# A change to a kernel

A Trainium2 kernel in raw Bass. Each change is traced through the code before it is run; then its result is given, and at the end why.

## The inputs

From the reference program:

~~~python
kernel_name = 'mk_flamingo_gated_d2_seqx_r8_ba0e2f'
~~~

The reference program's inputs, by name, type and shape:

~~~text
x: float32 [8, 56, 128]
ctx_1024: float32 [8, 1500, 128]
g_xattn: float32 [2]
g_ffn: float32 [2]
L0_ffn_w_q: float32 [128, 1024]
L0_ffn_keys: float32 [8, 32, 2, 64]
L0_ffn_w_down: float32 [8192, 128]
L0_ffn_w_up: float32 [8192, 128]
L1_xattn_Wq: float32 [128, 128]
L1_xattn_bq: float32 [128]
L1_xattn_Wk: float32 [128, 128]
L1_xattn_bk: float32 [128]
L1_xattn_Wv: float32 [128, 128]
L1_xattn_bv: float32 [128]
L1_xattn_Wo: float32 [128, 128]
L1_xattn_bo: float32 [128]
L1_ffn_W_router: float32 [128, 8]
L1_ffn_b_router: float32 [8]
L1_ffn_W1: float32 [8, 128, 512]
L1_ffn_b1: float32 [8, 512]
L1_ffn_W2: float32 [8, 512, 128]
L1_ffn_b2: float32 [8, 128]
~~~

## The kernel

This version passes the check below. Parts that the changes do not touch are left out, as marked.

~~~python
from contextlib import ExitStack
import concourse.bass as bass
from concourse import mybir
ALU = mybir.AluOpType
ACT = mybir.ActivationFunctionType
AX_X = mybir.AxisListType.X
F32 = mybir.dt.float32
BF16 = mybir.dt.bfloat16
I32 = mybir.dt.int32
U32 = mybir.dt.uint32
P = 128
BIG = 1.0e20
EPS = 1.0e-5
def view(ap, dims, offset=0):
    return bass.AP(tensor=ap.tensor, offset=ap.offset + offset, ap=[list(ap.ap[0])] + dims)
def build_gated_layers(nc, x, ctx_in, g_xattn, g_ffn, w_q, keys, w_tab, Wq, bq, Wk, bk, Wv, bv, Wo, bo,
                       W_router, b_router, W1, b1, W2, b2, out, stage=9):
    NB, NJ, D = x.shape
    NI = ctx_in.shape[1]
    TOK = NB * NJ
    LB = P // NB
    C = 100
    NS = NI // C
    assert NS * C == NI and NS < LB and D == P
    BS = LB * (NJ + NS - 2)
    STEPS = NJ + NS - 1
    PADJ = NS - 1
    JW = NJ + PADJ
    SLOT = C + 1
    PIECE = 500
    NPIECE = NI // PIECE
    SPP = PIECE // C
    TB = 5
    NTB = STEPS // TB
    assert NTB * TB == STEPS
    RING = 4
    DT_STEPS = PIECE // C
    JQ = NS * D + 3 * NS * NJ
    NHK, NK = keys.shape[0], keys.shape[1]
    FOLD = w_q.shape[1]
    NH = 16
# ... lines 42 to 53 stand in the diff
        def sb(name, shape, dt=F32):
            return ctx.enter_context(nc.sbuf_tensor(name, shape, dt))
        def sem(name):
            return ctx.enter_context(nc.semaphore(name))
        banks = ctx.enter_context(nc.psum_tensor("banks", [P, 8, 512], F32))
        ps = [banks[:, i, :] for i in range(8)]
        ctxT = sb("ctxT", [P, NB * NI])
        N_DIST, N_NAT, N_JUMP, N_R = NB * BS + P, RING * NS * D, NJ * C, (STEPS + 1) * SLOT
        arena = sb("arena", [P, N_DIST + N_NAT + N_JUMP + N_R])
# ... lines 63 to 66 left out
        R = arena[:, o_R:]
        N_B = TB * C
        work = sb("work", [P, 10 * N_B + TB * SLOT])
# ... lines 70 to 74 left out
        def later(rows, n, dt=F32):
            nonlocal taken
            words = n if dt == F32 else -(-n // 2)
            ap = work[0:rows, taken:taken + words]
            taken += words
            assert taken <= 10 * N_B + TB * SLOT
            return ap if dt == F32 else ap.bitcast(dt)
        twice1 = sb("twice1", [P, C])
        sq = jump[0:C, 0:NS * D]
        absum = jump[0:C, NS * D:NS * D + 2 * NS * NJ].rearrange("c (a n) -> c a n", a=2)
        dtmp = jump[0:C, NS * D + 2 * NS * NJ:NS * D + 3 * NS * NJ]
        aa = sb("aa", [C, NB, NS])
# ... lines 87 to 96 stand in the diff
        ones = sb("ones", [P, P])
        blk = sb("blk", [P, P])
        first = sb("first", [P, NB])
# ... lines 100 to 104 left out
        rowc2 = sb("rowc2", [C, NS])
        acc = sb("acc", [P, NJ])
        e_last = sb("e_last", [P, 1])
# ... lines 108 to 114 stand in the diff
        Am = work[0:C, o_am:o_am + 3 * NB // 2 * NJ].rearrange("c (a n) -> c a n", a=3)
        g4 = sb("g4", [P, 4])
        gt = sb("gt", [P, 4])
        x_tok = sb("x_tok", [TT, 4, D])
# ... lines 119 to 128 left out
        keyn = R[0:2 * NK, o_fold + FOLD:o_fold + 2 * FOLD].rearrange("k (c f) -> k c f", f=P)
# ... lines 130 to 141 left out
        vals = arena[:, o_nat:o_nat + NCH * NB * VW + 32]
        o_att = o_nat + NCH * NB * VW + 32
        Pt = arena[:, o_att:o_att + 2 * HQ].rearrange("p (r n) -> p r n", r=2)
# ... lines 145 to 148 left out
        Wq_sb, Wv_sb = later(P, D), later(P, D)
        WoAB = later(P, 2 * D).rearrange("p (a d) -> p a d", a=2)
        bvAB = sb("bvAB", [P, 2])
        cols = sb("cols", [P, 3])
        hm = sb("hm", [P, 2])
        QS = later(P, 3 * 2 * TOK, BF16).rearrange("p (x n) -> p x n", x=3)
        mx3 = sb("mx3", [2 * NJ, 2, NH // 2, NPIECE])
# ... lines 156 to 170 stand in the diff
        W2s = arena[:, NE * F:2 * NE * F].rearrange("p (u d) -> p u d", d=D)
        assert 2 * NE * F <= N_DIST
# ... lines 173 to 210 left out
        s_dtc = sem("distances_by_lane_copied")
# ... lines 212 to 217 left out
        s_desk = sem("jumps_deskewed")
# ... lines 219 to 229 left out
        s_tabs = sem("attention_tables_step")
        s_lane32 = sem("row_of_quarter_ready")
        s_et = sem("expert_tables_step")
        s_wk = sem("key_weights_loaded")
# ... lines 234 to 240 stand in the diff
        s_qs = sem("queries_split")
        s_qd = sem("query_parts_stored")
        s_qp = sem("query_parts_laid")
        s_one = sem("ones_rows_ready")
        s_keyz = sem("key_tiles_zeroed")
# ... lines 246 to 262 left out
        s_w = sem("attention_weights_loaded")
# ... lines 264 to 267 left out
        s_kp = sem("keys_projected")
        s_kev = sem("keys_evacuated")
# ... lines 270 to 277 left out
        s_pv = sem("values_weighted")
        s_oc = sem("head_sums_copied")
        s_den = sem("denominators_spread")
        s_ob = sem("heads_normalized")
# ... lines 282 to 299 left out
        def _(sp):
            sp.dma_start(x_tok[:, :, :], x.rearrange("b j d -> (b j) d").rearrange("(t p) d -> p t d", t=4)
                         ).then_inc(s_x, 16)
            for b in range(NB):
                if b >= RING:
                    sp.wait_ge(s_ct, NPIECE * (b - RING + 1))
                    sp.wait_ge(s_sq, b - RING + 1)
                sp.dma_start(nat[:, b % RING, :, :], ctx_in[b].rearrange("(s c) d -> c s d", c=C)
                             ).then_inc(s_nat[b], 16)
            sp.dma_start(Wk_sb[:, :], Wk[:, :]).then_inc(s_wk, 16)
            for i, src in enumerate((bq, bk, bo)):
                sp.dma_start(cols[:, i:i + 1], src.rearrange("(d a) -> d a", a=1)).then_inc(s_wk, 16)
            for b in range(RING):
                sp.wait_ge(s_ct, NPIECE * (b + RING + 1))
                sp.wait_ge(s_sq, b + RING + 1)
                sp.dma_start(nat[:, b, :, :], ctx_in[b].rearrange("(s c) d -> c s d", c=C)
                             ).then_inc(s_nat2[b], 16)
            sp.wait_ge(s_dt, NTB * TB // DT_STEPS)
# ... lines 318 to 322 left out
            for s in range(LB):
                sp.dma_start(view(jump[s:P - LB + s + 1:LB, :], [[1, NJ * C]]).rearrange("p (j c) -> p j c", c=C),
                             view(R[s:P - LB + s + 1:LB, :], [[SLOT, NJ], [1, C]], s * SLOT + 1)
                             ).then_inc(s_desk, 16)
            sp.wait_ge(s_keyz, 1)
            sp.dma_start(wq_sb[:, :], w_q[:, :]).then_inc(s_keys, 16)
            kv = keys.rearrange("(m a) k p f -> a p k m f", a=2)
            for a in range(2):
# ... lines 331 to 347 stand in the diff
                             ).then_inc(s_w, 16)
            sp.dma_start(Wr[:, :], W_router[:, :]).then_inc(s_w, 16)
            sp.dma_start(brB[:, :], bass.AP(tensor=b_router.tensor, offset=0, ap=[[0, TT], [1, NE]])
                         ).then_inc(s_w, 16)
            sp.dma_start(b2s[:, :], b2.rearrange("e d -> d e"), allow_slow_non_contiguous=True).then_inc(s_w, 16)
            sp.dma_start(b1s[:, :], b1.rearrange("e (c p) -> p (e c)", p=P), allow_slow_non_contiguous=True
                         ).then_inc(s_w, 16)
            def load_key_parts(b):
                for c, (kx, _) in enumerate(PRODUCTS):
# ... lines 357 to 364 stand in the diff
            sp.wait_ge(s_qs, 1)
            sp.dma_start(query_parts.rearrange("x p n -> p x n"), QS).then_inc(s_qd, 16)
            sp.wait_ge(s_qd, 16)
            for c, (_, qx) in enumerate(PRODUCTS):
                sp.dma_start(QP[2 * DH * c:2 * DH * (c + 1), :, :, :].rearrange("r m b n -> r m (b n)"),
                             query_parts[qx].rearrange("(m r) n -> r m n", r=2 * DH)).then_inc(s_qp, 16)
# ... lines 371 to 373 left out
            for b in range(2, NB):
                sp.wait_ge(s_s2, NCH * (b - 1))
# ... lines 376 to 381 left out
        def _(pool):
            n = 0
            def done(ins):
                nonlocal n
                n += 1
                ins.then_inc(s_pool, 1)
# ... lines 388 to 396 left out
            done(nc.gpsimd.affine_select(out=ident[:, :], in_=ident[:, :], compare_op=ALU.not_equal, fill=1.0,
                                         base=0, pattern=[[-1, P]], channel_multiplier=1))
            done(nc.gpsimd.affine_select(out=first[:, :], in_=first[:, :], compare_op=ALU.not_equal, fill=1.0,
                                         base=0, pattern=[[-LB, NB]], channel_multiplier=1))
            bv_ = blk[:, :].rearrange("p (b s) -> p b s", s=LB)
            done(nc.gpsimd.affine_select(out=bv_, in_=bv_, compare_op=ALU.is_ge, fill=0.0,
                                         base=0, pattern=[[-LB, NB], [0, LB]], channel_multiplier=1))
            pool.wait_ge(s_pool, n)
            nc.gpsimd.affine_select(out=bv_, in_=bv_, compare_op=ALU.is_ge, fill=0.0,
                                    base=LB - 1, pattern=[[LB, NB], [0, LB]], channel_multiplier=-1
                                    ).then_inc(s_const, 1)
            pool.wait_ge(s_bbe, 1)
            for b in range(NB):
# ... lines 410 to 412 left out
                nc.gpsimd.tensor_tensor(
                    absum[:, b % 2, :].rearrange("c (s j) -> c s j", j=NJ),
                    aa[:, b, :].unsqueeze(2).broadcast_to([C, NS, NJ]),
                    bbB[:, b * NJ:(b + 1) * NJ].unsqueeze(1).broadcast_to([C, NS, NJ]), ALU.add).then_inc(s_ab, 1)
            pool.wait_ge(s_const, 3)
            three = lambda a: a.rearrange("p (t c) -> p t c", c=C)
            def where_to(k):
                pool.wait_ge(s_sgn, k + 1)
                nc.gpsimd.tensor_tensor(three(wk[k % 2][2][:, :]), view(twice1[:, :], [[0, TB], [1, C]]),
                                        three(wk[k % 2][0][:, :]), ALU.add).then_inc(s_where, 1)
            for k in range(NTB):
# ... lines 424 to 429 left out
                nc.gpsimd.tensor_tensor(three(wk[k % 2][0][:, :]), R_slot(t, TB, 1, C), R_slot(t, TB, 0, C),
                                        ALU.subtract).then_inc(s_jin, 1)
                nc.gpsimd.tensor_tensor(
# ... lines 433 to 486 stand in the diff
            for t in range(4):
                pool.wait_ge(s_idx, 1)
                for h in range(NHK):
                    c = t * NHK + h
# ... lines 491 to 497 stand in the diff
            pool.wait_ge(s_one, 1)
            nc.gpsimd.iota(eiota[:, :, :], [[0, 4], [1, NE]], base=-NE, channel_multiplier=0,
# ... lines 500 to 502 left out
            nc.gpsimd.affine_select(out=sele, in_=sele, compare_op=ALU.not_equal, fill=1.0, base=0,
                                    pattern=[[-1, NE], [0, P]], channel_multiplier=1).then_inc(s_et, 1)
        @block.scalar
        def _(act):
# ... lines 507 to 513 left out
            nc.scalar.activation(xT[:, :], ps[0][:, 0:TOK], ACT.Copy).then_inc(s_xTe, 1)
            act.wait_ge(s_var, 1)
            act.wait_ge(s_const, 3)
            nc.scalar.activation(rstd[:, :], ps[0][:, 0:TOK], ACT.Sqrt, bias=epsc[:, 0:1]).then_inc(s_std, 1)
# ... lines 518 to 522 left out
            for b in range(NB):
# ... lines 524 to 528 left out
                for n in range(NPIECE - 1):
                    act.wait_ge(s_ct, NPIECE * b + n + 1)
                    nc.scalar.activation(ctxT[:, b * NI + n * PIECE:b * NI + (n + 1) * PIECE],
                                         ps[1 + n][:, 0:PIECE], ACT.Copy).then_inc(s_ctA, 1)
# ... lines 533 to 535 left out
            def lane_distances(q):
# ... lines 537 to 539 left out
                nc.scalar.activation(dts[:, (q % 2) * PIECE:(q % 2 + 1) * PIECE], ps[q % 2][:, 0:PIECE],
                                     ACT.Copy).then_inc(s_dtc, 1)
            lane_distances(0)
            lane_distances(1)
            for k in range(NTB):
# ... lines 545 to 550 left out
                nc.scalar.activation(h[:, :], h[:, :], ACT.Relu).then_inc(s_sgn, 1)
                act.wait_ge(s_jin, 2 * k + 2)
# ... lines 553 to 572 stand in the diff
            nc.scalar.activation(keyT[:, :], ps[7], ACT.Copy).then_inc(s_foldc, 1)
            for half in range(2):
                act.wait_ge(s_ex, half + 1)
                for par in range(2):
                    nc.scalar.activation(U[64 * par:64 * par + NJ, 2 * half:2 * half + 2, :],
                                         ps[6 + half][64 * par:64 * par + NJ, 0:2 * D].rearrange(
                                             "p (t d) -> p t d", d=D), ACT.Copy).then_inc(s_u, 1)
                if half == 0:
                    act.wait_ge(s_fold, 1)
                    nc.scalar.activation(fold[:, :], ps[1], ACT.Copy).then_inc(s_fold_sb, 1)
            def deviation(k):
                act.wait_ge(s_var, k + 1)
                nc.scalar.activation(rstd[:, :], ps[0][:, 0:TOK], ACT.Sqrt, bias=epsc[:, 0:1]).then_inc(s_std, 1)
            deviation(1)
            act.wait_ge(s_xnk, 1)
# ... lines 588 to 594 stand in the diff
                        act.wait_ge(s_vp, n + 1)
# ... lines 596 to 607 stand in the diff
                nc.scalar.activation(hcol[:, t, :], hcol[:, t, :], ACT.Gelu).then_inc(s_gelu, 1)
            if stage >= 3:
                deviation(2)
                def maxima_rows(b):
# ... lines 612 to 623 stand in the diff
                    for c in range(NCH):
                        g = b * NCH + c
                        rows = min(P, NI - c * P)
                        act.wait_ge(s_s2, g + 1)
                        if g >= 2:
                            act.wait_ge(s_pv, g - 1)
                        nc.scalar.activation(
                            Pt[0:rows, g % 2, :].rearrange("p (a n) -> p a n", a=2),
                            banks[0:rows, 2 + 2 * (g % 2):4 + 2 * (g % 2), 0:HQ // 2], ACT.Exp,
# ... lines 633 to 639 stand in the diff
                deviation(3)
                act.wait_ge(s_lgd, 1)
                nc.scalar.activation(rs[:, 5, :], rs[:, 4, :], ACT.Exp).then_inc(s_lge, 1)
                act.wait_ge(s_wtT, 1)
                nc.scalar.activation(wT, ps[2][0:NE, 0:TOK], ACT.Copy).then_inc(s_wtc, 1)
# ... lines 645 to 651 left out
                for e in range(NE):
# ... lines 653 to 657 left out
                    nc.scalar.activation(wBs[:, e % 2, :], ps[3 + e % 2][:, 0:TOK], ACT.Copy).then_inc(s_wbc, 1)
# ... lines 659 to 664 left out
        def _(ve):
            n = 0
            def link(ins):
                nonlocal n
                n += 1
                ins.then_inc(s_dve, 1)
                ve.wait_ge(s_dve, n)
# ... lines 672 to 684 left out
            nc.vector.tensor_copy(l32[:, :], lane_i[:, :]).then_inc(s_lane32, 1)
# ... lines 686 to 715 left out
            def d2_of(b):
# ... lines 717 to 720 left out
                for part, (lo, hi) in enumerate(((0, 8), (8, NS))):
                    bank = ps[4 + 2 * (b % 2) + part]
# ... lines 723 to 736 left out
            def memory_layer():
# ... lines 738 to 752 left out
                nc.vector.tensor_scalar(idx[:, :], idxf[:, :, :].rearrange("p t h -> p (t h)"),
                                        float(NK * NK + NK), None, ALU.add).then_inc(s_idx, 1)
# ... lines 755 to 757 left out
                def down(t):
# ... lines 759 to 761 left out
                    nc.vector.tensor_reduce(hcol[:, t, :], pr, AX_X, ALU.add).then_inc(s_hcol, 1)
# ... lines 763 to 777 left out
                nc.vector.scalar_tensor_tensor(out=xT[:, :], in0=ps[0][:, 0:TOK], scalar=gt[:, 2:3],
                                               in1=xT[:, :], op0=ALU.mult, op1=ALU.add).then_inc(s_xr, 1)
                ve.wait_ge(s_xr, 2)
            def attention_layer():
# ... lines 782 to 790 left out
                nc.vector.tensor_tensor(QS[:, 2, :], Qm, QS[:, 1, :], ALU.subtract).then_inc(s_qs, 1)
                def reduce_scores(b, u):
                    k = b * UNITS + u
                    ve.wait_ge(s_s1, k + 1)
                    nc.vector.tensor_reduce(mx3[:, b % 2, u // NPIECE, u % NPIECE:u % NPIECE + 1],
                                            ps[k % 2][0:2 * NJ, 0:PIECE], AX_X, ALU.max).then_inc(s_mx, 1)
                def split_maxima(b):
                    ve.wait_ge(s_mx, UNITS * (b + 1))
                    if b >= 1:
                        ve.wait_ge(s_nmt, b)
                    link(nc.vector.tensor_reduce(nmx[:, :], mx3[:, b % 2, :, :], AX_X, ALU.max))
                    link(nc.vector.tensor_scalar(nmx[:, :], nmx[:, :], -1.0, None, ALU.mult))
                    for i in range(3):
                        link(nc.vector.tensor_copy(npart[:, :, i], nmx[:, :]))
                        if i < 2:
                            link(nc.vector.tensor_tensor(nmx[:, :], nmx[:, :], npart[:, :, i], ALU.subtract))
                    nc.vector.memset(pad0[:, :], 0.0).then_inc(s_np, 1)
# ... lines 808 to 825 stand in the diff
                                            bvAB[:, :].unsqueeze(2).broadcast_to([P, 2, NJ]), ALU.add
                                            ).then_inc(s_ob, 1)
                for u in range(UNITS):
# ... lines 829 to 841 left out
                nc.vector.scalar_tensor_tensor(out=xT[:, :], in0=xc[:, :], scalar=gt[:, 1:2], in1=xT[:, :],
                                               op0=ALU.mult, op1=ALU.add).then_inc(s_xr, 1)
                ve.wait_ge(s_xr, 3)
            def expert_layer():
# ... lines 846 to 861 left out
                nc.vector.tensor_tensor(rs[:, 4, :], rs[:, 1, :], rs[:, 0, :], ALU.subtract).then_inc(s_lgd, 1)
# ... lines 863 to 867 left out
                nc.vector.tensor_tensor(e4(4), e4(1), wide(rs[:, 7, :]), ALU.mult).then_inc(s_rw, 1)
                for e in range(NE):
                    ve.wait_ge(s_yu, F // P * (e + 1))
                    ve.wait_ge(s_wbc, e + 1)
                    dst = xsq if e == 0 else xc
                    ins = nc.vector.scalar_tensor_tensor(
                        out=dst[:, :], in0=ps[7 if e % 2 else 0][:, 0:TOK], scalar=b2s[:, e:e + 1],
                        in1=wBs[:, e % 2, :], op0=ALU.add, op1=ALU.mult)
                    ins.then_inc(s_yc, 1)
# ... lines 877 to 949 left out
            def path_starts(i):
                half, s = i // NS, i % NS
# ... lines 952 to 958 left out
            for i in range(2 * NS):
                half, s = i // NS, i % NS
# ... lines 961 to 995 left out
        def _(pe):
# ... lines 997 to 1012 left out
            def dots(b):
                pe.wait_ge(s_ctA, (NPIECE - 1) * (b + 1))
# ... lines 1015 to 1017 left out
                for s in range(NS):
                    bank, o = (ps[4 + 2 * (b % 2)], s) if s < 8 else (ps[5 + 2 * (b % 2)], s - 8)
# ... lines 1020 to 1023 left out
            for b in range(NB):
                pe.wait_ge(s_nat[b], 16)
                for n in range(NPIECE):
                    if b >= 1:
                        if n < NPIECE - 1:
                            pe.wait_ge(s_ctA, (NPIECE - 1) * (b - 1) + n + 1)
# ... lines 1030 to 1040 left out
            for q in range(STEPS // DT_STEPS):
                if q >= 2:
                    pe.wait_ge(s_dtc, q - 1)
                for i in range(DT_STEPS):
                    t = q * DT_STEPS + i
# ... lines 1046 to 1069 stand in the diff
            pe.wait_ge(s_keys, 16 * 5)
            pe.wait_ge(s_kev, NKP)
            for c in range(8):
# ... lines 1073 to 1078 left out
            for half in range(2):
                pe.wait_ge(s_pm, half + 1)
                for i in range(NB // 2):
                    b = half * NB // 2 + i
                    pe.wait_ge(s_nat2[b], 16)
                    par, pair = b % 2, i // 2
                    for s in range(NS):
                        rows = nat[:, b, s, :] if b < RING else \
# ... lines 1087 to 1102 left out
            if stage >= 2:
                layernorm_sums(1)
                pe.wait_ge(s_xn, 2)
                for t in range(4):
                    last = nc.tensor.transpose(ps[4][0:TT, t * D:(t + 1) * D], xnT[:, t * TT:(t + 1) * TT],
                                               ident[:, :])
                last.then_inc(s_xnk, 1)
                pe.wait_ge(s_fold_sb, 1)
                for t in range(4):
# ... lines 1112 to 1118 stand in the diff
                            n = b * (NCH // 4) + i
                            if n >= 2:
                                pe.wait_ge(s_vc, n - 1)
                            for k in range(4):
                                c = 4 * i + k
                                rows = min(P, NI - c * P)
# ... lines 1125 to 1132 left out
            if stage >= 3:
                pe.wait_ge(s_xr, 2)
                layernorm_sums(2)
                pe.wait_ge(s_xn, 3)
# ... lines 1137 to 1143 stand in the diff
                        pe.wait_ge(s_kpl[b % 2], 16 * len(PRODUCTS) * (b // 2 + 1))
                    if k >= 2:
                        pe.wait_ge(s_mx, k - 1)
                    nc.tensor.matmul(ps[k % 2][0:2 * NJ, 0:PIECE],
                                     QP[0:NPR, u // NPIECE, b, :],
                                     KP[0:NPR, b % 2, u // NPIECE, (u % NPIECE) * PIECE:(u % NPIECE + 1) * PIECE],
                                     start=True, stop=True).then_inc(s_s1, 1)
                def maxima_to_rows(b):
                    pe.wait_ge(s_np, b + 1)
                    if b >= 2:
                        pe.wait_ge(s_ob, b - 1)
# ... lines 1155 to 1158 left out
                def weigh_values(g):
                    b, c = g // NCH, g % NCH
                    rows = min(P, NI - c * P)
# ... lines 1162 to 1173 stand in the diff
                for u in range(UNITS):
                    row_scores(0, u)
                maxima_to_rows(0)
                for b in range(NB):
                    pe.wait_ge(s_nmc, b + 1)
                    for c in range(NCH):
                        g = b * NCH + c
# ... lines 1181 to 1187 stand in the diff
                                                    KP[0:NPR + 3, b % 2, m, c * P:c * P + rows],
                                                    QP[0:NPR + 3, m, b, :], start=True, stop=True)
# ... lines 1190 to 1209 stand in the diff
                                            start=(half == 0), stop=(half == 1))
                last.then_inc(s_wo, 1)
# ... lines 1212 to 1279 left out
~~~

## The check

Each version is built for the chip and then run in the instruction-level simulator with its race detector on. The run must end, and the outputs must be finite and agree with the reference within bounds. A version can fail by a data race, a semaphore race, a deadlock, NaN or inf, wrong values, a read of memory that it has not written, or a refusal by the build. The simulator fills memory that was never written with NaN and refuses most reads of bytes that still belong to an earlier tile. The race detector takes semaphore waits and drains, with what follows from them, as order. Queue order serves between TensorE's matmuls and transposes, except in the row-tile case below; on another engine it does not order a compute instruction's write after an earlier compute instruction's read, whatever the distance. It also counts as data races, when nothing orders them, two engines on one PSUM bank and 32-partition quadrant, reads included; two matmuls from different row tiles of one tiling mode into one bank and quadrant; and two Pool instructions in which different Q7 cores both read or both write the same 16 partitions, the cores being counted from each operand's start partition. A wait on an engine's compute instruction covers its earlier compute instructions. Most reads of SBUF or PSUM bytes last written under another tensor's name are refused, padding included.

## Change 1, to the kernel above

~~~diff
--- before.py
+++ after.py
@@ -42,12 +42,19 @@
     DH = D // NH
     HQ = NH * NJ
     NCH = -(-NI // P)
-    VW = 6 * (3 * DH + 1)
+    VT, VTW = NH // 2, 2 * DH + 1
+    VW = VT * VTW
     UNITS = NH // 2 * NPIECE
     PRODUCTS = ((0, 0), (0, 1), (0, 2), (1, 0), (1, 1), (2, 0))
     NPR = len(PRODUCTS) * 2 * DH
-    NKP = NB * NPIECE
-    MAXROW_AT = 9
+    KPIECE = 375
+    KPB = NI // KPIECE
+    NKP = NB * KPB
+    EARLY = 12
+    assert KPIECE * KPB == NI and 2 * (NKP - EARLY) <= NJ - 1
+    BESIDE = [3, 3, 3, 2, 2, 2, 2, 2, 2, 3, 0, 0]
+    MAXROW_AT = 10
+    assert sum(BESIDE) == UNITS and len(BESIDE) == NCH
     NE, F = W1.shape[0], W1.shape[2]
     TT = TOK // 4
     with ExitStack() as ctx:
@@ -87,10 +94,10 @@
         bbB = jump[0:C, JQ:JQ + TOK]
         ident = sb("ident", [P, P])
         Wk_sb = sb("Wk_sb", [P, D])
-        assert (NB - RING) * NS * D + 2 * PIECE <= N_DIST
         o_kf = (NB - RING) * NS * D
-        kf = arena[:, o_kf:o_kf + 2 * PIECE].rearrange("p (r i) -> p r i", r=2)
-        kq = work[:, 2 * N_B:5 * N_B].bitcast(BF16).rearrange("p (r x i) -> p r x i", r=2, x=3)
+        assert o_kf + 3 * KPIECE <= N_DIST and 6 * KPIECE <= 5 * N_B
+        kf = arena[:, o_kf:o_kf + 3 * KPIECE].rearrange("p (r i) -> p r i", r=3)
+        kq = work[:, 2 * N_B:2 * N_B + 6 * KPIECE].bitcast(BF16).rearrange("p (r x i) -> p r x i", r=4, x=3)
         key_parts = nc.dram_tensor("key_parts", (NB, 3, P, NI), BF16, kind="Internal").ap()
         query_parts = nc.dram_tensor("query_parts", (3, P, 2 * TOK), BF16, kind="Internal").ap()
         meanw = sb("meanw", [P, P])
@@ -108,7 +115,7 @@
         hops = sb("hops", [P, 2, STEPS + 1])
         shf = sb("shf", [P, STEPS + 1])
         zt = mring[:, 0:NB * (NJ + 1)].rearrange("p (b j) -> p b j", b=NB)
-        EB = work[0:C, 6 * N_B:6 * N_B + NB * (NJ + 1)].rearrange("c (b j) -> c b j", b=NB)
+        EB = work[0:C, 7 * N_B:7 * N_B + NB * (NJ + 1)].rearrange("c (b j) -> c b j", b=NB)
         Pm = R[0:C, 0:NS * NB // 2 * NJ].rearrange("c (s n) -> c s n", s=NS)
         U = work[:, 8 * N_B:8 * N_B + NB // 2 * D].rearrange("p (t d) -> p t d", d=D)
         o_am = 8 * N_B + NB // 2 * D
@@ -156,15 +163,15 @@
         nmx = sb("nmx", [2 * NJ, NH // 2])
         npart = sb("npart", [2 * NJ, NH // 2, 3], BF16)
         identb = later(P, P, BF16)
-        Osb = arena[:, o_att + 6 * HQ:o_att + 6 * HQ + 6 * NJ]
-        assert o_att + 6 * HQ + 6 * NJ <= N_DIST + N_NAT + N_JUMP + N_R
-        num = later(P, 6 * NJ)
+        Osb = arena[:, o_att + 6 * HQ:o_att + 6 * HQ + 4 * NJ].rearrange("p (a m q) -> p a m q", a=2, m=2)
+        assert o_att + 6 * HQ + 4 * NJ <= N_DIST + N_NAT + N_JUMP + N_R
+        num = later(P, 4 * NJ).rearrange("p (i a q) -> p i a q", i=2, a=2)
         OAB = QS.rearrange("p x n -> p (x n)").bitcast(F32)[:, 0:2 * TOK].rearrange("p (a n) -> p a n", a=2)
         nd = later(P, 4 * NJ).rearrange("p (a n) -> p a n", a=2)
-        mk = sb("mk", [P, 6])
-        mku = sb("mku", [P, 2])
+        mk = sb("mk", [P, 2])
+        mku = sb("mku", [P, 1])
         sel = later(P, P)
-        mk2 = sb("mk2", [P, 6])
+        mk2 = sb("mk2", [P, 1])
         l32 = sb("l32", [P, 1])
         maxrows = ps[7].bitcast(BF16)[NPR:NPR + 3, 0:HQ].rearrange("p (m n) -> p m n", m=NH // 2)
         W1s = arena[:, 0:NE * F].rearrange("p (e f) -> p e f", e=NE)
@@ -234,7 +241,7 @@
         s_kr = sem("first_key_part_taken")
         s_k2 = sem("second_key_part_ready")
         s_ks = sem("keys_split")
-        s_kd = [sem("key_parts_stored_even"), sem("key_parts_stored_odd")]
+        s_kd = [sem(f"key_parts_stored{r}") for r in range(4)]
         s_kpl = [sem("key_parts_loaded_even"), sem("key_parts_loaded_odd")]
         s_am = sem("path_starts_ready")
         s_amu = sem("path_starts_used")
@@ -331,17 +338,11 @@
                 for p in range(2):
                     sp.dma_start(keyn[NK * a:NK * (a + 1), 4 * p:4 * p + 4, 64 * a:64 * a + 64], kv[a, p]
                                  ).then_inc(s_keys, 16)
-            for n in range(NKP):
-                sp.wait_ge(s_ks, n + 1)
-                i = n % NPIECE
-                sp.dma_start(key_parts[n // NPIECE, :, :, i * PIECE:(i + 1) * PIECE].rearrange("x p i -> p x i"),
-                             kq[:, n % 2, :, :]).then_inc(s_kd[n % 2], 16)
             sp.wait_ge(s_wz, 1)
             for dst, src in ((Wq_sb, Wq), (Wv_sb, Wv)):
                 sp.dma_start(dst, src[:, :]).then_inc(s_w, 16)
-            G = 3 * DH
-            for g in range(6):
-                r = min(G, D - G * g)
+            r = G = 2 * DH
+            for g in range(VT):
                 q, half = 32 * (g % 4), g // 4
                 sp.dma_start(WoAB[q:q + r, half, :], Wo[G * g:G * g + r, :]).then_inc(s_w, 16)
                 sp.dma_start(bvAB[q:q + r, half:half + 1], bv[G * g:G * g + r].rearrange("(d a) -> d a", a=1)
@@ -357,8 +358,8 @@
                     sp.dma_start(KP[2 * DH * c:2 * DH * (c + 1), b % 2, :, :],
                                  key_parts[b, kx].rearrange("(m r) i -> r m i", r=2 * DH)
                                  ).then_inc(s_kpl[b % 2], 16)
-            for par in range(2):
-                sp.wait_ge(s_kd[par], 16 * NKP // 2)
+            for r in range(4):
+                sp.wait_ge(s_kd[r], 16 * NKP // 4)
             sp.wait_ge(s_vc, NCH // 4 * NB)
             for b in range(2):
                 load_key_parts(b)
@@ -433,54 +434,44 @@
                     three(wk[k % 2][1][:, :]), R_slot(t + 1, TB, 0, C),
                     three(mring[:, (k % 2) * TB * C:(k % 2 + 1) * TB * C]), ALU.subtract).then_inc(s_jin, 1)
             where_to(NTB - 1)
-            pool.wait_ge(s_desk, 16 * LB)
-            nc.gpsimd.memset(keyn, 0.0).then_inc(s_keyz, 1)
-            for n in range(NKP):
-                pool.wait_ge(s_kev, n + 1)
-                nc.gpsimd.tensor_tensor(kf[:, n % 2, :], kf[:, n % 2, :], kq[:, n % 2, 0, :], ALU.subtract
-                                        ).then_inc(s_kr, 1)
-                pool.wait_ge(s_k2, n + 1)
-                nc.gpsimd.tensor_tensor(kq[:, n % 2, 2, :], kf[:, n % 2, :], kq[:, n % 2, 1, :], ALU.subtract
-                                        ).then_inc(s_ks, 1)
+            for n in range(NKP + 1):
+                if n == EARLY + 4:
+                    pool.wait_ge(s_desk, 16 * LB)
+                    nc.gpsimd.memset(keyn, 0.0).then_inc(s_keyz, 1)
+                if n < NKP:
+                    pool.wait_ge(s_kev, n + 1)
+                    nc.gpsimd.tensor_tensor(kf[:, n % 3, :], kf[:, n % 3, :], kq[:, n % 4, 0, :], ALU.subtract
+                                            ).then_inc(s_kr, 1)
+                if n >= 1:
+                    pool.wait_ge(s_k2, n)
+                    m = n - 1
+                    nc.gpsimd.tensor_tensor(kq[:, m % 4, 2, :], kf[:, m % 3, :], kq[:, m % 4, 1, :], ALU.subtract
+                                            ).then_inc(s_ks, 1)
             s_t = s_tabs
             done2 = lambda ins: ins.then_inc(s_t, 1)
             pool.wait_ge(s_lane32, 1)
-            for i in range(3):
-                for half in range(2):
-                    done2(nc.gpsimd.tensor_scalar(mk[:, 3 * half + i:3 * half + i + 1], l32[:, :], float(DH * i), None,
-                                                  ALU.is_ge))
-                    done2(nc.gpsimd.tensor_scalar(mk2[:, 3 * half + i:3 * half + i + 1], l32[:, :],
-                                                  float(DH * (i + 1)), None, ALU.is_lt))
-            pool.wait_ge(s_t, 12)
-            done2(nc.gpsimd.tensor_tensor(mk[:, :], mk[:, :], mk2[:, :], ALU.mult))
-            pool.wait_ge(s_t, 13)
-            done2(nc.gpsimd.memset(mk[32:64, 4:6], 0.0))
-            done2(nc.gpsimd.memset(mk[64:P, 3:6], 0.0))
-            pool.wait_ge(s_t, 15)
-            done2(nc.gpsimd.tensor_tensor(mku[:, :], mk[:, 0:6:3], mk[:, 1:6:3], ALU.add))
-            pool.wait_ge(s_t, 16)
-            done2(nc.gpsimd.tensor_tensor(mku[:, :], mku[:, :], mk[:, 2:6:3], ALU.add))
-            pool.wait_ge(s_t, 17)
-            done2(nc.gpsimd.tensor_scalar(mku[:, :], mku[:, :], -1.0, 1.0, ALU.mult, ALU.add))
+            done2(nc.gpsimd.tensor_scalar(mk[:, 0:1], l32[:, :], float(DH), None, ALU.is_lt))
+            done2(nc.gpsimd.tensor_scalar(mk2[:, :], l32[:, :], float(2 * DH), None, ALU.is_lt))
+            pool.wait_ge(s_t, 2)
+            done2(nc.gpsimd.tensor_tensor(mk[:, 1:2], mk2[:, :], mk[:, 0:1], ALU.subtract))
+            done2(nc.gpsimd.tensor_scalar(mku[:, :], mk2[:, :], -1.0, 1.0, ALU.mult, ALU.add))
             done2(nc.gpsimd.memset(bvAB[:, :], 0.0))
             pool.wait_ge(s_uT, 1)
-            for par in range(2):
-                pool.wait_ge(s_kd[par], 16 * NKP // 2)
+            for r in range(4):
+                pool.wait_ge(s_kd[r], 16 * NKP // 4)
             nc.gpsimd.iota(kiota, [[0, 2 * NHK], [1, NK]], base=-NK, channel_multiplier=0,
                            allow_small_or_imprecise_dtypes=True)
-            pool.wait_ge(s_t, 19)
+            pool.wait_ge(s_t, 5)
             nc.gpsimd.memset(WoAB, 0.0).then_inc(s_wz, 1)
-            vt = vals[:, 0:NCH * NB * VW].rearrange("p (c g w) -> p c g w", g=6, w=3 * DH + 1)
-            done2(nc.gpsimd.memset(vt[:, :, 5, DH:3 * DH], 0.0))
-            done2(nc.gpsimd.memset(vt[:, :, :, 3 * DH], 1.0))
+            vt = vals[:, 0:NCH * NB * VW].rearrange("p (c g w) -> p c g w", g=VT, w=VTW)
+            done2(nc.gpsimd.memset(vt[:, :, :, 2 * DH], 1.0))
             done2(nc.gpsimd.memset(vals[:, NCH * NB * VW:], 0.0))
-            done2(nc.gpsimd.memset(vt[:, NCH - 1::NCH, 0, 0:7], 0.0))
-            done2(nc.gpsimd.memset(Osb, 0.0))
+            done2(nc.gpsimd.memset(vt[:, NCH - 1::NCH, 0, 0:32 - VTW], 0.0))
             done2(nc.gpsimd.memset(sel, 0.0))
             done2(nc.gpsimd.memset(identb, 0.0))
-            pool.wait_ge(s_t, 26)
+            pool.wait_ge(s_t, 10)
             selv = sel.rearrange("p (t m) -> p t m", m=32)
-            done2(nc.gpsimd.affine_select(out=selv, in_=selv, compare_op=ALU.not_equal, fill=1.0, base=-3 * DH,
+            done2(nc.gpsimd.affine_select(out=selv, in_=selv, compare_op=ALU.not_equal, fill=1.0, base=-2 * DH,
                                           pattern=[[-32, 4], [0, 32]], channel_multiplier=1))
             done2(nc.gpsimd.affine_select(out=identb, in_=identb, compare_op=ALU.not_equal, fill=1.0, base=0,
                                           pattern=[[-1, P]], channel_multiplier=1))
@@ -491,7 +482,7 @@
                     nc.gpsimd.indirect_dma_start(
                         out=gath[:, t, h, :], out_offset=None, in_=w_tab[:, :],
                         in_offset=bass.IndirectOffsetOnAxis(ap=idx[:, c:c + 1], axis=0)).then_inc(s_gath[t], 16)
-            pool.wait_ge(s_t, 28)
+            pool.wait_ge(s_t, 12)
             pool.wait_ge(s_vc, NCH // 4 * NB)
             nc.gpsimd.memset(ctxT[NPR:NPR + 3, :], 1.0 + 0x3F80 / 2.0 ** 23).then_inc(s_one, 1)
             pool.wait_ge(s_otok, 4)
@@ -553,20 +544,27 @@
                 nc.scalar.activation(g[:, :], g[:, :], ACT.Copy, scale=1.0e14, bias=1.0).then_inc(s_act, 1)
             act.wait_ge(s_jump, NTB)
             act.wait_ge(s_wk, 16 * 4)
-            for n in range(NKP + 1):
+            for n in range(NKP + 2):
                 if n < NKP:
                     act.wait_ge(s_kp, n + 1)
-                    if n >= 2:
-                        act.wait_ge(s_ks, n - 1)
-                        act.wait_ge(s_kd[n % 2], 16 * (n // 2))
-                    nc.scalar.activation(kf[:, n % 2, :], ps[1 + n % 3][:, 0:PIECE], ACT.Identity,
-                                         bias=cols[:, 1:2])
-                    nc.scalar.activation(kq[:, n % 2, 0, :], ps[1 + n % 3][:, 0:PIECE], ACT.Identity,
-                                         bias=cols[:, 1:2]).then_inc(s_kev, 1)
-                if n >= 1:
+                    if n >= 3:
+                        act.wait_ge(s_ks, n - 2)
+                    if n >= 4:
+                        act.wait_ge(s_kd[n % 4], 16 * (n // 4))
+                    bank = ps[1 + n % 3][:, 0:KPIECE]
+                    nc.scalar.activation(kf[:, n % 3, :], bank, ACT.Identity, bias=cols[:, 1:2])
+                    nc.scalar.activation(kq[:, n % 4, 0, :], bank, ACT.Identity, bias=cols[:, 1:2]
+                                         ).then_inc(s_kev, 1)
+                if 1 <= n <= NKP:
+                    m = n - 1
                     act.wait_ge(s_kr, n)
-                    nc.scalar.activation(kq[:, (n - 1) % 2, 1, :], kf[:, (n - 1) % 2, :], ACT.Copy
-                                         ).then_inc(s_k2, 1)
+                    nc.scalar.activation(kq[:, m % 4, 1, :], kf[:, m % 3, :], ACT.Copy).then_inc(s_k2, 1)
+                if n >= 2:
+                    m = n - 2
+                    act.wait_ge(s_ks, n - 1)
+                    i = m % KPB * KPIECE
+                    act.dma_start(key_parts[m // KPB, :, :, i:i + KPIECE].rearrange("x p i -> p x i"),
+                                  kq[:, m % 4, :, :]).then_inc(s_kd[m % 4], 16)
             act.wait_ge(s_foldT, 1)
             nc.scalar.activation(wqT[:, 0:FOLD // 2], ps[1], ACT.Copy)
             nc.scalar.activation(wqT[:, FOLD // 2:], ps[2], ACT.Copy)
@@ -588,7 +586,7 @@
             nc.scalar.activation(x_tok[:, :, :], ps[4][0:TT, :].rearrange("p (t d) -> p t d", d=D), ACT.Copy
                                  ).then_inc(s_xnc, 1)
             if stage >= 3:
-                act.wait_ge(s_tabs, 26)
+                act.wait_ge(s_tabs, 12)
                 for b in range(NB):
                     for i in range(NCH // 4):
                         n = b * (NCH // 4) + i
@@ -596,12 +594,11 @@
                         tail = NI - (NCH - 1) * P if i == NCH // 4 - 1 else P
                         for r, c0, c1 in ((P, 0, 4),) if tail == P else ((P, 0, 3), (tail, 3, 4)):
                             dst = vals[0:r, (b * NCH + 4 * i + c0) * VW:(b * NCH + 4 * i + c1) * VW].rearrange(
-                                "p (c g w) -> p c g w", g=6, w=3 * DH + 1)
-                            src = ps[4 + n % 2][0:r, c0 * D:c1 * D].rearrange("p (c d) -> p c d", d=D)
-                            nc.scalar.activation(dst[:, :, 0:5, 0:3 * DH],
-                                                 src[:, :, 0:15 * DH].rearrange("p c (g w) -> p c g w", g=5),
-                                                 ACT.Copy)
-                            last = nc.scalar.activation(dst[:, :, 5, 0:DH], src[:, :, 15 * DH:], ACT.Copy)
+                                "p (c g w) -> p c g w", g=VT, w=VTW)
+                            last = nc.scalar.activation(
+                                dst[:, :, :, 0:2 * DH],
+                                ps[4 + n % 2][0:r, c0 * D:c1 * D].rearrange("p (c g w) -> p c g w", g=VT, w=2 * DH),
+                                ACT.Copy)
                         last.then_inc(s_vc, 1)
             for t in range(4):
                 act.wait_ge(s_hcol, t + 1)
@@ -612,12 +609,7 @@
                     act.wait_ge(s_nmt, b + 1)
                     nc.scalar.activation(QP[NPR:NPR + 3, :, b, :], maxrows, ACT.Copy).then_inc(s_nmc, 1)
                 def head_sums(b):
-                    act.wait_ge(s_pv, NCH * (b + 1))
-                    if b >= 1:
-                        act.wait_ge(s_ob, b)
-                    nc.scalar.activation(Osb[:, 0:3 * NJ], ps[6][:, 0:3 * NJ], ACT.Copy)
-                    nc.scalar.activation(Osb[0:32, 3 * NJ:6 * NJ], ps[6][0:32, 3 * NJ:6 * NJ], ACT.Copy)
-                    nc.scalar.activation(Osb[32:64, 3 * NJ:4 * NJ], ps[6][32:64, 3 * NJ:4 * NJ], ACT.Copy
+                    nc.scalar.activation(Osb.rearrange("p a m q -> p (a m q)"), ps[6][:, 0:4 * NJ], ACT.Copy
                                          ).then_inc(s_oc, 1)
                 maxima_rows(0)
                 for b in range(NB):
@@ -633,7 +625,7 @@
                             scale=float(DH) ** -0.5).then_inc(s_exp, 1)
                         if c == 1 and b >= 1:
                             head_sums(b - 1)
-                        if c == MAXROW_AT + 1 and b + 1 < NB:
+                        if c == MAXROW_AT and b + 1 < NB:
                             maxima_rows(b + 1)
                 head_sums(NB - 1)
             if stage >= 4:
@@ -808,18 +800,15 @@
                     ve.wait_ge(s_np, b + 1)
                 def normalize(b):
                     ve.wait_ge(s_den, b + 1)
-                    O3 = Osb.rearrange("p (m q) -> p m q", q=NJ)
-                    n3 = num.rearrange("p (m q) -> p m q", q=NJ)
-                    mkb = mk[:, :].unsqueeze(2).broadcast_to([P, 6, NJ])
-                    pick = view(num, [[3 * NJ, 2], [1, NJ], [NJ, 3]])
+                    den = ps[7][:, 0:4 * NJ].rearrange("p (a m q) -> p a m q", a=2, m=2)
                     two = lambda i: nd[:, i, :].rearrange("p (a q) -> p a q", a=2)
-                    link(nc.vector.tensor_tensor(n3, O3, mkb, ALU.mult))
-                    link(nc.vector.tensor_reduce(two(0), pick, AX_X, ALU.add))
-                    link(nc.vector.tensor_tensor(n3, ps[7][:, 0:6 * NJ].rearrange("p (m q) -> p m q", q=NJ), mkb,
-                                                 ALU.mult))
-                    link(nc.vector.tensor_reduce(two(1), pick, AX_X, ALU.add))
-                    link(nc.vector.tensor_tensor(two(1), two(1), mku[:, :].unsqueeze(2).broadcast_to([P, 2, NJ]),
-                                                 ALU.add))
+                    nc.vector.tensor_scalar(num[:, 0, :, :], Osb[:, :, 0, :], mk[:, 0:1], None, ALU.mult)
+                    link(nc.vector.tensor_scalar(num[:, 1, :, :], den[:, :, 0, :], mk[:, 0:1], mku[:, 0:1],
+                                                 ALU.mult, ALU.add))
+                    for i, src in enumerate((Osb, den)):
+                        last = nc.vector.scalar_tensor_tensor(out=two(i), in0=src[:, :, 1, :], scalar=mk[:, 1:2],
+                                                              in1=num[:, i, :, :], op0=ALU.mult, op1=ALU.add)
+                    link(last)
                     link(nc.vector.reciprocal(nd[:, 1, :], nd[:, 1, :]))
                     link(nc.vector.tensor_tensor(two(0), two(0), two(1), ALU.mult))
                     nc.vector.tensor_tensor(OAB[:, :, b * NJ:(b + 1) * NJ], two(0),
@@ -1046,24 +1035,26 @@
                     src = view(dist[:, :], [[JW - 1, P]], t + PADJ)
                     last = nc.tensor.transpose(ps[q % 2][:, i * C:(i + 1) * C], src, ident[0:C, 0:C])
                 last.then_inc(s_dt, 1)
+            pe.wait_ge(s_wk, 16 * 4)
+            def keys_of(n, part):
+                if n >= 3 and part == 0:
+                    pe.wait_ge(s_kev, n - 2)
+                lo, hi = (0, KPIECE // 2) if part == 0 else (KPIECE // 2, KPIECE)
+                ins = nc.tensor.matmul(ps[1 + n % 3][:, lo:hi], Wk_sb[:, :],
+                                       ctxT[:, n * KPIECE + lo:n * KPIECE + hi], start=True, stop=True)
+                if part == 1:
+                    ins.then_inc(s_kp, 1)
+            pe.wait_ge(s_dtc, NTB)
+            for n in range(EARLY):
+                keys_of(n, 0)
+                keys_of(n, 1)
             for j in range(NJ - 1, 0, -1):
                 pe.wait_ge(s_hit, NJ - j)
                 nc.tensor.matmul(ps[4][:, j:j + 1], blk[:, :], acc[:, j:j + 1], start=True, stop=True
                                  ).then_inc(s_hop, 1)
                 i = NJ - 1 - j
-                if i == 0:
-                    pe.wait_ge(s_wk, 16 * 4)
-                if i < 2 * NKP:
-                    n, part = i // 2, i % 2
-                    if n >= 3 and part == 0:
-                        pe.wait_ge(s_kev, n - 2)
-                    w = PIECE // 2
-                    ins = nc.tensor.matmul(ps[1 + n % 3][:, part * w:(part + 1) * w], Wk_sb[:, :],
-                                           ctxT[:, n * PIECE + part * w:n * PIECE + (part + 1) * w],
-                                           start=True, stop=True)
-                    if part == 1:
-                        ins.then_inc(s_kp, 1)
-            assert 2 * NKP <= NJ - 1
+                if i < 2 * (NKP - EARLY):
+                    keys_of(EARLY + i // 2, i % 2)
             pe.wait_ge(s_z, 1)
             nc.tensor.matmul(ps[5][0:C, 0:NB * (NJ + 1)], ones[:, 0:C],
                              zt[:, :, :].rearrange("p b j -> p (b j)"), start=True, stop=True).then_inc(s_eb, 1)
@@ -1112,7 +1103,7 @@
                     nc.tensor.matmul(ps[t][0:TT, :], xnT[:, t * TT:(t + 1) * TT], fold[:, :],
                                      start=True, stop=True).then_inc(s_sim, 1)
                 if stage >= 3:
-                    pe.wait_ge(s_w, 16 * 18)
+                    pe.wait_ge(s_w, 16 * 22)
                     pe.wait_ge(s_xnc, 1)
                     for b in range(NB):
                         for i in range(NCH // 4):
@@ -1137,7 +1128,7 @@
                 nc.tensor.matmul(ps[1][:, 0:TOK], Wq_sb, xnT[:, :], start=True, stop=True).then_inc(s_q, 1)
                 pe.wait_ge(s_qp, 16 * len(PRODUCTS))
                 pe.wait_ge(s_one, 1)
-                pe.wait_ge(s_tabs, 28)
+                pe.wait_ge(s_tabs, 12)
                 def row_scores(b, u):
                     k = b * UNITS + u
                     if u == 0:
@@ -1162,12 +1153,11 @@
                     pe.wait_ge(s_exp, g + 1)
                     if c == 0 and b >= 1:
                         pe.wait_ge(s_oc, b)
-                    for t in range(6):
-                        w = min(3, NH - 3 * t) * NJ
-                        q, o = 32 * (t % 4), (t // 4) * 3 * NJ
-                        v0 = (g * 6 + t) * (3 * DH + 1)
-                        last = nc.tensor.matmul(ps[6][q:q + 32, o:o + w], vals[0:rows, v0:v0 + 32],
-                                                Pt[0:rows, g % 2, 3 * t * NJ:3 * t * NJ + w],
+                    for t in range(VT):
+                        q, o = 32 * (t % 4), (t // 4) * 2 * NJ
+                        v0 = (g * VT + t) * VTW
+                        last = nc.tensor.matmul(ps[6][q:q + 32, o:o + 2 * NJ], vals[0:rows, v0:v0 + 32],
+                                                Pt[0:rows, g % 2, 2 * t * NJ:2 * (t + 1) * NJ],
                                                 start=(c == 0 and t < 4), stop=(c == NCH - 1),
                                                 skip_group_check=True)
                     last.then_inc(s_pv, 1)
@@ -1181,7 +1171,11 @@
                         rows = min(P, NI - c * P)
                         if g >= 2:
                             pe.wait_ge(s_exp, g - 1)
+                        first_unit = sum(BESIDE[:c])
+                        units = list(range(first_unit, first_unit + BESIDE[c])) if b + 1 < NB else []
                         for m in range(NH // 2):
+                            if m % 4 == 0 and len(units) > 1:
+                                row_scores(b + 1, units.pop(0))
                             bank = ps[2 + 2 * (g % 2) + m // (NH // 4)]
                             o = m % (NH // 4) * 2 * NJ
                             last = nc.tensor.matmul(bank[0:rows, o:o + 2 * NJ],
@@ -1190,20 +1184,19 @@
                         last.then_inc(s_s2, 1)
                         if g >= 1:
                             weigh_values(g - 1)
-                        if b + 1 < NB and c < UNITS // 3:
-                            for u in range(3 * c, 3 * c + 3):
-                                row_scores(b + 1, u)
+                        for u in units:
+                            row_scores(b + 1, u)
                         if c == 3 and b >= 1:
                             pe.wait_ge(s_oc, b)
                             pe.wait_ge(s_nmc, b + 1)
-                            nc.tensor.matmul(ps[7][:, 0:6 * NJ], sel, Osb, start=True, stop=True
+                            nc.tensor.matmul(ps[7][:, 0:4 * NJ], sel, Osb.rearrange("p a m q -> p (a m q)"), start=True, stop=True
                                              ).then_inc(s_den, 1)
                         if c == MAXROW_AT and b + 1 < NB:
                             maxima_to_rows(b + 1)
                 weigh_values(NB * NCH - 1)
                 pe.wait_ge(s_oc, NB)
                 pe.wait_ge(s_ob, NB - 1)
-                nc.tensor.matmul(ps[7][:, 0:6 * NJ], sel, Osb, start=True, stop=True).then_inc(s_den, 1)
+                nc.tensor.matmul(ps[7][:, 0:4 * NJ], sel, Osb.rearrange("p a m q -> p (a m q)"), start=True, stop=True).then_inc(s_den, 1)
                 pe.wait_ge(s_ob, NB)
                 for half in range(2):
                     last = nc.tensor.matmul(ps[0][:, 0:TOK], WoAB[:, half, :], OAB[:, half, :],
~~~

### Trace

**Step 1. Hunks in order.**
- Constants: VT = NH/2 and VTW = 2·DH+1 replace six value tiles of 3·DH+1. Also KPIECE 375, KPB, NKP, EARLY 12, BESIDE, and MAXROW_AT 9→10.
- kf gets 3 slots and kq 4. EB moves to 7·N_B.
- Osb, num, mk, mku, mk2 change shape.
- s_kd becomes four semaphores.
- SP loses the key stores. Wo and bv loads become eight pairs. The key waits change.
- Pool: key split skewed by one, keyz memset moved, new masks, vals memsets, sel and the s_tabs counts.
- ACT: key loop over NKP+2 with stores on its own queue; value copies; head_sums loses its waits; maxima_rows one chunk earlier.
- Vector: normalize rewritten.
- PE: keys_of, weigh_values over eight tiles, row scores spread by BESIDE, den matmul of 4·NJ columns.

**Step 2. Sizes.** PIECE 500 with NPIECE 3 fits the split (8, NS) and KPIECE·KPB. NI = 1500 gives NS 15, LB 16, NB 8, NCH 12, UNITS 24. BESIDE sums to 9+12+3 = 24 with 12 entries, as asserted. NKP = 32. The old assert needed 2·24 ≤ NJ−1, and the new one needs 2·20 = 40. KPIECE·KPB = 1500. `6 * KPIECE` = 2250 ≤ 2500. kf ends at 7680+1125 = 8805. For any NJ ≥ 49 (old assert), with NJ ≡ 1 mod 5 from TB, NJ ≥ 51, so BS ≥ 1024 and N_DIST ≥ 8320. If NJ were 51 the assert would fail; at 56, N_DIST = 8·16·69+128 = 8960 and it holds. NJ itself is 56, by the printed shape of `x`.

**Step 3. Work overlap.** kq covers 1000 to 3250 of work and EB starts at 3500, so they are disjoint. The old EB position 3000 would have collided; the move closes that.

**Step 4. Key pipeline, possible cycle?** PE keys_of(n) for n ≥ 3 waits s_kev n−2. ACT trip n waits s_kp n+1, s_ks n−2 and s_kd[n%4] ≥ 16·(n//4). Pool trip n takes kev n+1, then k2 n, giving ks n.
- Trip 0: ACT evacuates 0, and Pool subtracts (kr 1).
- Trip 1: ACT evacuates 1, waits kr 1, gives k2 1; Pool gives kr 2, then ks 1.
- Trip 3: ACT waits ks 1, which covers Pool's last read of kf slot 0.
- Trip 4: kq slot 0 needs s_kd[0] ≥ 16. That store was issued in ACT trip 2 after ks 1.
- Trip 31: kd[3] ≥ 112, seven stores of slot 3, the seventh being m = 27 in trip 29.
- Trips 32 and 33 store m = 30 and 31. Each s_kd ends at 128 = 16·32/4.

Pool waits for s_desk at n = 16. PE needs only kev 9 before its hops, so the early twelve need no hop. No cycle. One store at a time is in flight per kd semaphore, since the ACT wait precedes the next one.

**Step 5. Early banks.** keys_of writes ps[1..3] after `pe.wait_ge(s_dtc, NTB)`. There are STEPS/5 = NTB evacuations, all covered. The Vector side's evacuation of the third context piece, ps[3], has its PE wait in lines left out.

**Step 6. s_w and s_tabs counts.** s_w: 2 weights, 8·2 for Wo and bv, 4 others = 22, matching `16 * 22`. s_tabs: two compares, mk1, mku, bvAB = 5. Then ones column, padding, first 15 tail columns, sel, identb = 10. Two affine_selects = 12. Every wait (2, 5, 10, 12) matches.

**Step 7. Value tiles.** v0 = (g·8+t)·17, and 32 columns reach 15 into the next tile. For t = 7 of chunk 10 with 128 rows, they reach columns 0 to 14 of chunk 11, whose rows 92 to 127 ACT never writes. `vt[:, NCH - 1::NCH, 0, 0:32 - VTW]` zeroes those 15. Past the last tile the zeroed 32 columns serve. ps[6] flags: start on c = 0, t < 4 clears each quadrant once, and t ≥ 4 overwrites clear bits in its own columns. All 4·NJ columns in all quadrants are written, so the removal of Osb's memset is harmless.

**Step 8. Normalize.** Lanes 0–7 are the first head, 8–15 the second, 16 the sum. sel is one where p = 32t+16. The denominator is den0·mk0+mku, then +den1·mk1, nonzero in every lane with positive sums. Each instruction has at most one PSUM tensor. The unlinked first scalar multiply is covered by the next link. Values hold.

**Step 9. Score spreading.** At c = 3, units 0 to 10 are issued before the den matmul, where there were 12. A smaller demand on s_mx before s_den cannot create a new cycle. All 24 are issued by c = 9, and maxima_to_rows comes at c = 10 on PE. ACT's maxima_rows at c = 10 follows exp g, and PE's earlier part of c = 10 needs only s_exp g. No cycle.

**Step 10. head_sums lost `act.wait_ge(s_pv, NCH * (b + 1))` and `act.wait_ge(s_ob, b)`.** Does something else order the read of ps[6]? Inside the loop it runs at c == 1, after `act.wait_ge(s_pv, g - 1)` with g = 12b+1. That wait is for s_pv ≥ 12b, exactly all chunks of batch b−1. PE's next start on ps[6] waits `s_oc, b`. The loop calls are ordered for ps[6].

For Osb, head_sums(b−1) needs s_ob b−1. PE's maxima_to_rows(b) in iteration b−1 waited s_ob b−1 for b ≥ 2, and the later s_s2 that ACT awaits follows it. Ordered as well.

**Step 11. The last call, `head_sums(NB - 1)`.** It has no c == 1 exp in front. ACT's last waits are at g = 95: s_s2 ≥ 96 and s_pv ≥ 94. Then comes the exp (s_exp 96), then at once the read of ps[6][:, 0:4·NJ]. PE's `weigh_values(NB * NCH - 1)` starts only after s_exp 96 and writes ps[6] in all four quadrants. Its wait on s_exp orders it behind the exp, not against the following read. weigh_values(94) has s_pv 95, also not awaited. PE waits `s_oc, NB` only after issuing these matmuls. So ACT's read and PE's writes share bank 6 and every quadrant with no edge. The Trainium skill's PSUM page calls two engines there at once a collision. The sum could also miss chunks 94 and 95.

**Step 12. The same call on Osb.** It needs s_ob 7 for normalize(6), whose den matmul is at b = 7, c = 3. PE waits `s_ob, NB - 1` only after s_oc NB, and ACT never waits for it. This is a second unordered pair, with Vector's read of Osb.

**Step 13. Weighing.** The loop calls close through the exp's s_pv wait, but the tail call has nothing to replace the removed one. That pair is unordered on every schedule, so the detector should report it. Missing partial sums would be a value fault behind it. The forecast is a data race on ps[6] between the final head_sums and the last value matmuls.

Verdict before the run: it fails with a data race (chance of passing: 4 in 100).

### Result

The version failed with a data race.

~~~text
PsumBankConflict: PSUM bank conflict (core 0): Activation READ(banks) and the earlier PE WRITE(banks) both use PSUM bank 6, partitions 0-31, and nothing orders them: the earlier instruction is PE instruction #2486 and engine Activation is only synchronized with PE instructions through #2481.
Prior Instruction I-6437 :  PE Matmult out=[dt.float32@banks_set+3184:[[4096, 32], [1, 112]]] in=[dt.float32@arena_set+22496:[[29411, 128], [1, 112]], dt.float32@arena_set+21812:[[29411, 128], [1, 32]]] start_tensor_calc=False stop_tensor_calc=False tile_size=(128, 32) tile_position=(0, 0) 
Current Instruction I-1483 : ACT Activation out=[dt.float32@arena_set+27424:[[29411, 128], [1, 224]]] in=[dt.float32@banks_set+3072:[[4096, 128], [1, 224]], 0, 1, 0] func=ActivationFunctionType.Copy  update:S[head_sums_copied]++1
~~~

## Trying a fix

Step 11 found it: Activation I-1483 is the final `head_sums(NB - 1)` reading bank 6, and PE #2486 (I-6437) is tile t = 4 of `weigh_values(94)`, beyond #2481. The tail needs `s_pv` at 96 and, for step 12's Osb pair, `s_ob` at 7; loop calls stay covered.

~~~diff
--- before.py
+++ after.py
@@ -628,4 +628,6 @@
                         if c == MAXROW_AT and b + 1 < NB:
                             maxima_rows(b + 1)
+                act.wait_ge(s_pv, NCH * NB)
+                act.wait_ge(s_ob, NB - 1)
                 head_sums(NB - 1)
             if stage >= 4:
~~~

The wait for `s_pv` 96 orders the read after both last chunks in every quadrant, and `s_ob` 7 orders the Osb write after normalize(6). No cycle arises: the last value matmuls need only `s_exp` 96, issued earlier, and normalize(6) needs the den matmul at b = 7, c = 3. The risk left is a fault in normalize, the output projection or expert layer, or in the values, hidden until now; the traced arithmetic holds. Chance of passing: 90 in 100.

The patched version passed the check.

The run confirms that both waits before the tail call satisfy the check and close no cycle; the patched version was not run on a chip. The patch cures the fault and keeps the loop calls free of the removed waits. It gives up only the tail copy's unordered start. No run had the `s_pv` wait without `act.wait_ge(s_ob, NB - 1)`, so the need for the second wait rests on the code. The printed code shows no other place to mend.

## Why change 1 failed

The rule is the check's: two engines on one PSUM bank and quadrant race unless waits or drains, with what follows from them, order the two accesses. The Trainium skill's PSUM page states the hazard for silicon: such a pair at once raises an error, and reads can return wrong data. Before the change, the wait inside `head_sums` protected the tail call. A chip could be harmed, since sums lacking chunks 94 or 95 could also be copied (not run).

The trace in hindsight. Step 11 decided it, and step 12's second pair is real by the code, though no message names it; the patched version orders both. Step 1's phrase on ACT's `maxima_rows`, "one chunk earlier", is false: it stays at c = 10 (9 + 1 before, 10 now), while PE's `maxima_to_rows` moves from 9 to 10; step 9 uses the right chunk. NJ in step 2 is borne out by the message: 112 = 2·NJ gives 56, N_DIST 8960 holds kf's end at 8805, and the printed row width 29411 equals 8960 + 7680 + 5600 + 7171. Step 5 left the ps[3] wait to unprinted lines, and step 9 did not name the Vector engine's order of reductions and `normalize`, which stands in lines left out; the patched version's pass clears both for the check.

To carry over. When a wait is dropped from a helper because its in-loop calls inherit the order from a neighbouring wait, recompute the inherited count for the call after the loop, for each buffer the helper reads or overwrites.
